# A change to a kernel

A Trainium2 kernel in raw Bass. Each change is traced through the code before it is run; then its result is given, and at the end why.

## The inputs

The reference program's inputs, by name, type and shape:

~~~text
x: float32 [2, 512, 128]
ctx_1024: float32 [2, 154, 128]
fside_Bx16xSxS2_0: float32 [2, 16, 512, 154]
fside_BxSxS2_0: float32 [2, 512, 154]
mask_BxS2_bk0: bool [2, 154]
mask_BxS2_ik0: int32 [2, 154]
g_xattn: float32 [4]
g_ffn: float32 [4]
L0_xattn_Wq: float32 [128, 1024]
L0_xattn_Wk: float32 [128, 1024]
L0_xattn_Wv: float32 [128, 1024]
L0_xattn_Wo: float32 [1024, 128]
L0_xattn_bo: float32 [128]
L0_ffn_router_w: float32 [32, 128]
L0_ffn_expert_weights: float32 [32, 128, 128]
L1_xattn_Wq: float32 [128, 128]
L1_xattn_bq: float32 [128]
L1_xattn_Wk: float32 [128, 128]
L1_xattn_bk: float32 [128]
L1_xattn_Wv: float32 [128, 128]
L1_xattn_bv: float32 [128]
L1_xattn_Wo: float32 [128, 128]
L1_xattn_bo: float32 [128]
L1_ffn_U1: float32 [128, 32]
L1_ffn_V1: float32 [32, 512]
L1_ffn_b1: float32 [512]
L1_ffn_U2: float32 [512, 32]
L1_ffn_V2: float32 [32, 128]
L1_ffn_b2: float32 [128]
L2_xattn_Wq: float32 [128, 128]
L2_xattn_bq: float32 [128]
L2_xattn_Wk: float32 [128, 128]
L2_xattn_bk: float32 [128]
L2_xattn_Wv: float32 [128, 128]
L2_xattn_bv: float32 [128]
L2_xattn_beta_risk: float32 []
L2_xattn_beta_prio: float32 []
L2_xattn_beta_impl: float32 []
L2_ffn_weight: float32 [128, 128]
L2_ffn_bias: float32 [128]
L3_xattn_q_w: float32 [128, 128]
L3_xattn_q_b: float32 [128]
L3_xattn_k_w: float32 [128, 128]
L3_xattn_k_b: float32 [128]
L3_xattn_v_w: float32 [128, 128]
L3_xattn_v_b: float32 [128]
L3_ffn_gate_w: float32 [16, 128]
L3_ffn_expert_bias: float32 [16]
L3_ffn_w1: float32 [16, 64, 128]
L3_ffn_b1: float32 [16, 64]
L3_ffn_w2: float32 [16, 128, 64]
L3_ffn_b2: float32 [16, 128]
L3_ffn_w3: float32 [16, 64, 128]
L3_ffn_b3: float32 [16, 64]
L3_ffn_sw1: float32 [128, 128]
L3_ffn_sb1: float32 [128]
L3_ffn_sw2: float32 [128, 128]
L3_ffn_sb2: float32 [128]
L3_ffn_sw3: float32 [128, 128]
L3_ffn_sb3: float32 [128]
~~~

## The kernel

This version passes the check below. Parts that the changes do not touch are left out, as marked.

~~~python
from contextlib import ExitStack
import concourse.bass as bass
from concourse import mybir
F32 = mybir.dt.float32
# ... lines 5 to 10 stand in the diff
AX = mybir.AxisListType
B, S, D, SK = 2, 512, 128, 154
KM, KR = 128, SK - 128
RR = 4 * KR
KP = 160
TILES = S // 128
HALVES = 16
HT = S
BR = 3
NP = 6
E0, E3 = 32, 16
# ... lines 22 to 24 left out
UNITS = {0: 8, 2: 16, 6: 16}
LAGS = {0: 3, 2: 2, 6: 2}
PARTS = [(0, 0), (0, 1), (1, 0), (1, 1), (0, 2), (2, 0), (1, 2)]
CR = 16 * len(PARTS) + 1
def kind(q):
    return KINDS[q // 2]
def layer(q):
    return q // 4
def steps(q, first, last):
    n_units, lag = UNITS[q // 2], LAGS[q // 2]
    pair0 = n_units // 2 - 1
    for k in range(first, last):
        if k < n_units:
            yield "scores", k
        if q // 2 == 0 and 2 <= k <= n_units + 1:
# ... lines 40 to 56 stand in the diff
    return steps(q, 0, 2)
def rest_steps(q, part):
    d = 2 if layer(q) == 0 else 3
# ... lines 60 to 62 left out
def rest_units(part):
    return (range(2, 5), range(5, 8), range(8, 16))[part]
def walk(head, tail, stats, turn, project, rest):
    for part in (stats, turn, project):
        part(0)
    for q in range(HALVES):
        head(q)
        if q > 0:
            tail(q - 1)
        for i, part in enumerate((stats, turn, project)):
            if q + 1 < HALVES:
                part(q + 1)
            rest(q, i)
    tail(HALVES - 1)
PREP = [("k", 1), ("v", 1, 0), ("v", 1, 1), ("k", 3), ("v", 3, 0), ("v", 3, 1), ("k", 2), ("v", 2, 0), ("v", 2, 1)]
def moe3_units(part):
    return (range(1, 3), range(3, 5), range(5, F3N - 1))[part]
def t_uses():
    keys = []
    for h in range(8):
        keys += [("k0", h), ("v0", h)]
    keys += [("a0", h) for h in range(8)]
    keys += [("vo", b, i) for b in range(B) for i in range(2)] + [("vr", b) for b in range(B)]
    def of_steps(q, events):
# ... lines 87 to 94 stand in the diff
        if kind(q) == "attn":
            of_steps(q, head_steps(q))
    def tail(q):
# ... lines 98 to 103 left out
    def project(q):
        if kind(q) in ("attn", "attn2") and q >= 2:
            keys.append(("q", q))
        elif kind(q) in ("moe0", "moe3"):
            keys.append(("logits", q))
        elif kind(q) == "lowrank":
            keys.append(("p1", q))
# ... lines 111 to 127 left out
def s_uses():
    keys = []
# ... lines 130 to 133 left out
def build(nc, t, out):
    T_USE = {key: (i % 2, i // 2) for i, key in enumerate(t_uses())}
    S_USE = {key: (i % 2, i // 2) for i, key in enumerate(s_uses())}
    P_KEYS = [(q, n) for q in range(HALVES) for n in range(UNITS[q // 2] if kind(q) == "attn" else
                                                           1 if kind(q) == "attn2" else 0)]
    P_USE = {key: i for i, key in enumerate(P_KEYS)}
# ... lines 140 to 146 stand in the diff
        def sb(name, shape, dt=F32):
            return ctx.enter_context(nc.sbuf_tensor(name, shape, dt))
        def ps(name, cols):
# ... lines 150 to 157 stand in the diff
        x = sb("x", [128, 8, D])
# ... lines 159 to 176 left out
        routerT = sb("routerT", [128, E0])
# ... lines 178 to 184 stand in the diff
        v1 = sb("v1", [32, 512])
# ... lines 186 to 196 stand in the diff
        vo_rem = keyed[:, 4608:5120].rearrange("p (b u d) -> p b u d", b=B, u=2)
        vm = {i: keyed[:, 640 * (i - 1):640 * (i - 1) + 1280].rearrange("p (b g c) -> p b g c", b=B, g=4)
              for i in (1, 3)}
        vr = {i: sb(f"vr{i}", [RR, B, 128]) for i in (1, 3)}
# ... lines 201 to 212 left out
        qT = sb("qT", [128, HT])
        parts = sb("parts", [128, 3, HT], BF16)
        left = sb("left", [128, HT])
# ... lines 216 to 219 left out
        rstd = sb("rstd", [128, TILES])
# ... lines 221 to 230 stand in the diff
        spare = sb("spare", [128, 4])
# ... lines 232 to 236 left out
        mult0, acc0 = (early[:, 2 * i:2 * i + 2].rearrange("p i h c -> p i (h c)") for i in range(2))
        red0 = sb("red0", [128, D])
        lg = sb("lg", [128, TILES, 32])
        lsel = sb("lsel", [128, TILES, 32])
# ... lines 241 to 246 stand in the diff
        gsum = sb("gsum", [128, 2, TILES])
# ... lines 248 to 262 left out
        psO = ps("psO", 512)
# ... lines 264 to 270 left out
        s_full, s_free = ([sem(f"s_{w}{i}") for i in range(2)] for w in ("full", "free"))
        m_full, m_free, o_full, o_free = (sem(n) for n in ("m_full", "m_free", "o_full", "o_free"))
# ... lines 273 to 285 left out
        split = sem("split")
        q_stacked = [sem(f"q_stacked{i}") for i in range(4)]
# ... lines 288 to 295 stand in the diff
        acc_first = sem("acc_first")
        mult_ready = sem("mult_ready")
        acc_added = sem("acc_added")
# ... lines 299 to 307 left out
        def t_bank(key):
            return psT[T_USE[key][0]]
# ... lines 310 to 313 left out
        def wait_t_full(eng, key):
            i, n = T_USE[key]
            eng.wait_ge(t_full[i], n + 1)
        def wait_t_read(eng, key):
            i, n = T_USE[key]
            eng.wait_ge(t_free[i], n + 1)
        def slot(q, n):
            return slot_view[:, S_USE[q, n][0]]
# ... lines 322 to 325 left out
        def wait_s_full(eng, q, n):
            i, k = S_USE[q, n]
            eng.wait_ge(s_full[i], k + 1)
        def wait_s_read(eng, q, n):
            i, k = S_USE[q, n]
            eng.wait_ge(s_free[i], k + 1)
        def wait_exp_done(eng, q, n):
            if layer(q) == 1:
                eng.wait_ge(bias_exp_done, BIAS_USE[q, n] + 1)
            elif kind(q) == "attn2":
                eng.wait_ge(exp_out, EXP_OUT[q])
            else:
                wait_s_read(eng, q, n)
        EXP_IN = {2: 1, 3: 2, 14: 3, 15: 4}
        EXP_OUT = {2: 1, 3: 2, 8: 3, 9: 4, 14: 5, 15: 6}
        STACKS = {("k", 1): 0, ("k", 3): 1, 4: 2, 5: 3, 12: 4, 13: 5}
# ... lines 342 to 355 left out
        def tile_of(q, n):
            return n // (UNITS[q // 2] // TILES), n % (UNITS[q // 2] // TILES)
# ... lines 358 to 378 left out
        def _(sp):
            def load(name, dst, src):
                sp.dma_start(dst, src).then_inc(loaded[name], 16)
# ... lines 382 to 415 left out
            def stack_queries(q):
# ... lines 417 to 419 left out
                if q >= 12:
                    wait_s_full(sp, q - 8, UNITS[6] - 1)
                src = t["parts"][:, :, :].rearrange("(a r) n c -> r a n c", r=16)
                for c, (part, _) in enumerate(PARTS):
                    sp.dma_start(qs[q % 2][16 * c:16 * c + 16, :, :], src[:, :, part, :]).then_inc(
# ... lines 425 to 432 left out
            for i in range(BR, 8):
                if i == BR + 2:
                    stack_queries(5)
                old = i - BR
# ... lines 437 to 443 stand in the diff
                sp.wait_ge(x_final, b + 1)
# ... lines 445 to 448 left out
        def _(pe):
            mm = nc.tensor.matmul
            def begin_t(key):
                wait_t_free(pe, key)
                return t_bank(key)
            def end_t(ins, key):
                ins.then_inc(t_full[T_USE[key][0]], 1)
            def prepare0():
                pe.wait_ge(loaded["const"], 16)
# ... lines 458 to 490 left out
            def prepare(key):
                bank = begin_t(key)
                i = key[1]
                wk, wv, bv = {1: (wk1, wv1, bv1), 2: (wk2, wv2, bv2), 3: (wk3, wv3, bv3)}[i]
                if key[0] == "k":
                    last = mm(bank[:, 0:B * KP], wk, ctx_all, start=True, stop=True)
                else:
                    b = key[2]
                    mm(bank[:, 0:128], ctxT[:, b, 0:KM], wv, start=True, stop=False)
                    mm(bank[:, 0:128], ones[0:1, :], bv, start=False, stop=True)
                    lhs = ctxT[:, b, KM:SK] if i == 2 else ctx_rem[:, b, :]
                    o = bank[0:lhs.shape[1], 128:256]
                    mm(o, lhs, wv, start=True, stop=False)
                    last = mm(o, ones[0:1, 0:lhs.shape[1]], bv, start=False, stop=True)
                end_t(last, key)
            def scores(q, n):
# ... lines 507 to 511 left out
                if i == 0:
                    for g in range(4):
                        last = mm(sl[:, g, 0:SK], xnT[b][:, tok], a0[:, 4 * u + g, b, 0:SK], start=True, stop=True)
                else:
                    for g in range(2):
# ... lines 517 to 534 stand in the diff
                if layer(q) == 0:
# ... lines 536 to 549 left out
            def values(q, p):
                b, i, nu = q % 2, layer(q), UNITS[q // 2] // TILES
                use = O_USE[q, p]
# ... lines 553 to 556 left out
                if use > 0:
                    pe.wait_ge(o_free, use)
                src = pT[:, use % 2]
                if i == 0:
                    for c in range(8):
                        mm(psO[:, 0:256], vo_main[:, b, c, :], src[:, c, :], start=c == 0, stop=False)
# ... lines 563 to 575 stand in the diff
                use = O_USE[q, p]
                bank = begin_t(key)
                pe.wait_ge(o_free, use + 1)
# ... lines 579 to 587 left out
            def run_steps(q, events):
                for what, n in events:
                    if what == "scores":
# ... lines 591 to 598 stand in the diff
                        finish(q, n)
            def tokens_major(key, lhs_of, rhs):
                bank = begin_t(key)
# ... lines 602 to 605 left out
            def expert_unit(q, n):
# ... lines 607 to 614 left out
                last.then_inc(s_full[S_USE[q, n][0]], 1)
            def lowrank_unit(q, n):
# ... lines 617 to 622 left out
                last.then_inc(s_full[S_USE[q, n][0]], 1)
            def moe3_unit(q, n):
                wait_s_free(pe, q, n)
                sl = slot(q, n)
                for g, w in enumerate((w1T, w3T)):
                    last = mm(sl[:, 2 * g:2 * g + 2, :].rearrange("p g c -> p (g c)"), w[:, n, :], xnT[q % 2][:, :],
                              start=True, stop=True)
                last.then_inc(s_full[S_USE[q, n][0]], 1)
# ... lines 631 to 637 stand in the diff
                    pe.wait_ge(o_free, O_USE[q, 0])
                else:
                    wait_t_read(pe, ("gb", q, n))
                src = h3[:, 0, :] if n == 0 else hg[:, n % 2, :]
                last = mm(psO[:, :], w2T[:, n, :], src, start=n == 0, stop=n == F3N - 1)
                last.then_inc(o_full if n == F3N - 1 else y_done, 1)
            def project(q):
                b, k = q % 2, kind(q)
                pe.wait_ge(xnT_ready, q + 1)
                if k in ("attn", "attn2") and q >= 2:
                    key = ("q", q)
                    bank = begin_t(key)
                    w = {1: wq1, 2: wq2, 3: wq3}[layer(q)]
                    end_t(mm(bank[:, :], w, xnT[b][:, :], start=True, stop=True), key)
                elif k in ("moe0", "moe3"):
                    if q == 2:
                        pe.wait_ge(loaded["routerT"], 16)
                    if q == 14:
                        pe.wait_ge(loaded["gate3T"], 16)
                    tokens_major(("logits", q), lambda tt: xnT[b][:, 128 * tt:128 * tt + 128],
                                 (routerT if k == "moe0" else gate3T)[:, :])
                elif k == "lowrank":
                    if q == 6:
                        for n in ("u1", "v1", "u2", "v2b"):
                            pe.wait_ge(loaded[n], 16)
                    key = ("p1", q)
                    bank = begin_t(key)
                    end_t(mm(bank[0:32, :], u1[:, :], xnT[b][:, :], start=True, stop=True), key)
# ... lines 666 to 702 left out
            def rest(q, part):
# ... lines 704 to 740 left out
                elif k == "moe3":
                    if part == 0:
                        moe3_out(q, 0)
                        key = ("gates", q)
# ... lines 745 to 752 stand in the diff
                        gate_spread(q, 1)
# ... lines 754 to 757 left out
            def tail(q):
# ... lines 759 to 764 left out
                elif k == "attn2":
                    wait_t_read(pe, ("main", q))
                    wait_t_read(pe, ("rem", q))
# ... lines 768 to 791 left out
        def _(dve):
            v = nc.vector
            chain = [0]
            def tick(ins):
                chain[0] += 1
                ins.then_inc(dve_done, 1)
            def settle():
                dve.wait_ge(dve_done, chain[0])
            def link(ins):
                tick(ins)
                settle()
            def copy(dst, src):
                return v.tensor_copy(dst, src)
            def free_t(ins, key):
                ins.then_inc(t_free[T_USE[key][0]], 1)
# ... lines 807 to 873 left out
            def maxima(q, n):
# ... lines 875 to 878 left out
                if layer(q) == 1:
# ... lines 880 to 882 left out
                    use = BIAS_USE[q, n]
                    if use >= 2:
                        dve.wait_ge(bias_exp_done, use - 1)
                    part = bias1[:, (TILES * b + tt) % BR, 4 * u:4 * u + 4, :]
                    v.tensor_tensor(scores_sb[:, use % 2, :, :], src, part, ALU.add).then_inc(
                        s_free[S_USE[q, n][0]], 1)
                    src = scores_sb[:, use % 2, :, :]
                    wait_s_read(dve, q, n)
                v.tensor_reduce(negmax[:, ring, :], src, AX.X, ALU.max, negate=True).then_inc(max_ready, 1)
            def reciprocals(q, n):
# ... lines 893 to 916 stand in the diff
                        copy_turned(nc.vector, copy, q, n)
                    elif what == "finish":
                        t0 = TILES * (q % 2) + 2 * n
                        add_to_x(q, ("fin", q, n), range(t0, t0 + 2), 256)
            def gating(q):
                first = kind(q) == "moe0"
                ne = E0 if first else E3
# ... lines 924 to 954 left out
                else:
                    link(v.tensor_scalar(e, e, 1.0, None, ALU.add))
                    link(v.reciprocal(e, e))
                link(v.tensor_tensor(e, e, hit[:, 0, :, 0:ne], ALU.mult))
                if not first:
# ... lines 960 to 967 stand in the diff
                tile = TILES * (q % 2) + tt
                wait_s_full(dve, q, n)
                w = gate[:, q % 2, tt, 8 * part:8 * part + 8].rearrange("p (g e) -> p g e", g=4)
                src = slot(q, n).rearrange("p g (e d) -> p g e d", e=2)
                w = w.unsqueeze(3).broadcast_to([128, 4, 2, 128])
                if part == 0:
                    if tile >= 2:
                        dve.wait_ge(acc_read, tile - 1)
                    dst, done = acc0[:, tile % 2, :], s_free[S_USE[q, n][0]]
                else:
                    m = 3 * tile + part - 1
                    if m >= 2:
# ... lines 980 to 985 stand in the diff
                settle()
                v.tensor_reduce(red0[:, :], acc0[:, tile % 2, :].rearrange("p (e d) -> p d e", e=8), AX.X,
                                ALU.add).then_inc(acc_read, 1)
# ... lines 989 to 992 left out
            def quantise(src, scale, tmp, dst, sig):
# ... lines 994 to 997 left out
                v.tensor_tensor(dst, tmp[0], tmp[1], ALU.subtract).then_inc(sig, 1)
            def project(q):
                k = kind(q)
# ... lines 1001 to 1010 stand in the diff
                b, k = q % 2, kind(q)
                if k == "attn":
# ... lines 1013 to 1019 stand in the diff
                        dve.wait_ge(loaded["phi"], 16)
                    sc = scores_sb[:, q % 2, :, :]
                    v.scalar_tensor_tensor(sc, phi[:, TILES * b:TILES * b + TILES, :], coef[:, 1:2],
                                           slot(q, 0)[:, :, 0:SK], ALU.mult, ALU.add).then_inc(
# ... lines 1024 to 1028 left out
            def moe3_hidden(q, n):
                use = (q - 14) * F3N + n
                wait_s_full(dve, q, n)
                dve.wait_ge(silu_ready, use + 1)
# ... lines 1033 to 1038 left out
                v.scalar_tensor_tensor(dst.rearrange("p (g c) -> p g c", g=2), slot(q, n)[:, 2:4, :], b3,
                                       a1[:, use % 2, :].rearrange("p (g c) -> p g c", g=2),
                                       ALU.add, ALU.mult).then_inc(s_free[S_USE[q, n][0]], 1)
# ... lines 1042 to 1048 left out
                elif n == 2 and q == 15:
                    dve.wait_ge(o_full, O_USE[14, 0] + 1)
                free_t(v.tensor_tensor(hg[:, n % 2, :], dst, t_bank(key)[:, :], ALU.mult), key)
            def rest(q, part):
                b, k = q % 2, kind(q)
                if k == "attn":
# ... lines 1055 to 1063 stand in the diff
                    free_t(v.tensor_copy(pT[:, 0, 0:2, :].rearrange("p a c -> p (a c)"), t_bank(key)[:, :]), key)
                elif q == 10 and part == 2:
# ... lines 1066 to 1075 left out
                    v.tensor_scalar(am2[:, 2:4], ident[0:2, 0:2], am2[:, 0:1], None, ALU.mult).then_inc(am_ready, 1)
# ... lines 1077 to 1094 left out
            def tail(q):
                b, k = q % 2, kind(q)
                half = range(TILES * b, TILES * b + TILES)
# ... lines 1098 to 1103 stand in the diff
                    wait_t_full(dve, key)
                    xs = x[:, half.start:half.stop, :]
                    free_t(v.scalar_tensor_tensor(xs.rearrange("p t d -> p (t d)"), t_bank(key)[:, :], fsc[:, 6:7],
# ... lines 1107 to 1109 left out
                elif k == "moe3":
# ... lines 1111 to 1115 left out
                    v.scalar_tensor_tensor(xs, t_bank(key)[:, :], tg[:, s:s + 1], xs, ALU.mult,
                                           ALU.add).then_inc(x_final, 1)
# ... lines 1118 to 1126 left out
        def _(act):
            a = nc.scalar.activation
            def copy(dst, src):
                return a(dst, src, ACT.Copy)
            def free_t(ins, key):
                ins.then_inc(t_free[T_USE[key][0]], 1)
            def load(name, dst, src):
                act.dma_start(dst, src).then_inc(loaded[name], 16)
# ... lines 1135 to 1160 left out
            def prepare(key):
                wait_t_full(act, key)
                bank, i = t_bank(key), key[1]
                if key[0] == "k":
                    if i == 2:
                        last = a(kT2[:, :, :].rearrange("p b k -> p (b k)"), bank[:, 0:B * KP], ACT.Identity, bias=bk2)
                    else:
                        if i == 3:
                            act.wait_ge(split, 1)
                        last = a(left[:, 0:B * SK].rearrange("p (b k) -> p b k", b=B),
                                 bank[:, 0:B * KP].rearrange("p (b k) -> p b k", b=B)[:, :, 0:SK],
                                 ACT.Identity, bias=bk1 if i == 1 else bk3)
                else:
                    b = key[2]
                    if i == 2:
                        copy(v2m[:, b, :], bank[:, 0:128])
                        last = copy(v2r[:, b, :], bank[0:KR, 128:256])
                    else:
                        copy(vm[i][:, b, :, :].rearrange("p g (u c) -> p g u c", u=4)[:, :, :, 0:8],
                             bank[:, 0:128].rearrange("p (g u d) -> p g u d", g=4, u=4))
                        for g in range(4):
                            last = a(vr[i][:, b, :].rearrange("p (u c) -> p u c", u=4)[:, :, 8 * g:8 * g + 8],
                                     bank[0:RR, 128:256].rearrange("p (u c) -> p u c", u=4)[:, :, 8 * g:8 * g + 8],
                                     ACT.Copy, scale=rmask[0:RR, g:g + 1])
                free_t(last, key)
            def turn(q):
                key = ("ln", q)
                wait_t_full(act, key)
                copy(xnT[q % 2][:, :], t_bank(key)[:, :]).then_inc(xnT_ready, 1)
                act.wait_ge(xnT_ready, q + 1)
                free_t(copy(spare[:, 0:1], t_bank(key)[:, 0:1]), key)
            def exps(q, n):
                ring = P_USE[q, n] % NP
                if P_USE[q, n] >= NP:
                    old = P_KEYS[P_USE[q, n] - NP]
                    wait_t_full(act, ("t", *old) if kind(old[0]) == "attn" else ("rem", old[0]))
                act.wait_ge(max_ready, P_USE[q, n] + 1)
                if layer(q) == 1:
                    src = scores_sb[:, BIAS_USE[q, n] % 2, :, :]
                elif kind(q) == "attn2":
# ... lines 1201 to 1214 stand in the diff
                    last.then_inc(exp_out, 1)
                else:
                    last.then_inc(s_free[S_USE[q, n][0]], 1)
            def run_steps(q, events):
                for what, n in events:
                    if what == "scores":
# ... lines 1221 to 1235 stand in the diff
                        a(oT[:, use % 2, :], psO[:, 0:256], ACT.Identity, bias=bo0).then_inc(o_free, 1)
            def gate_exp(q):
                act.wait_ge(exp_in, EXP_IN[q])
# ... lines 1239 to 1244 stand in the diff
                if use >= 2:
                    wait_s_read(act, q if n >= 2 else q - 1, n - 2 if n >= 2 else n - 2 + F3N)
                b1 = sb1 if n == 0 else eb1[:, n - 1:n]
                a(a1[:, use % 2, :].rearrange("p (g c) -> p g c", g=2), slot(q, n)[:, 0:2, :], ACT.Silu,
                  bias=b1).then_inc(silu_ready, 1)
            def project(q):
                if kind(q) in ("moe0", "moe3"):
                    gate_exp(q)
                elif kind(q) == "lowrank":
                    key = ("p1", q)
                    wait_t_full(act, key)
                    free_t(copy(p1, t_bank(key)[0:32, :]), key)
            def head(q):
                k = kind(q)
                if k == "attn":
# ... lines 1260 to 1265 stand in the diff
                k = kind(q)
                if k == "attn":
                    run_steps(q, tail_steps(q))
                elif k == "moe3":
                    silu(q, F3N - 1)
                    act.wait_ge(o_full, O_USE[q, 0] + 1)
                    a(oT3, psO[:, :], ACT.Identity, bias=sb2).then_inc(o_free, 1)
            def rest(q, part):
# ... lines 1274 to 1285 stand in the diff
                        for c in range(2):
                            ins = a(hidden[:, 2 * n + c, :].rearrange("p (g c) -> p g c", g=2),
                                    slot(q, n)[:, 2 * c:2 * c + 2, :], ACT.Gelu_apprx_tanh,
                                    bias=fb1[:, 2 * n + c:2 * n + c + 1])
                            ins.then_inc(hidden_ready, 1)
                        act.wait_ge(hidden_ready, (q - 6) * 4 + 2 * n + 2)
                        copy(spare[:, 2:3], slot(q, n)[:, 0, 0:1]).then_inc(s_free[S_USE[q, n][0]], 1)
# ... lines 1293 to 1299 left out
                elif k == "moe3":
                    if part == 0:
# ... lines 1302 to 1308 stand in the diff
            walk(head, tail, lambda q: None, turn, project, rest)
        @block.gpsimd
        def _(pool):
# ... lines 1312 to 1316 left out
            def link(ins):
# ... lines 1318 to 1334 stand in the diff
                p = probs[:, i % NP, :, :]
                g.tensor_tensor(p, p, rsums[:, i % NP, :].unsqueeze(1).broadcast_to([128, SK, 4]),
                                ALU.mult).then_inc(probs_ready, 1)
# ... lines 1338 to 1341 left out
            def stats_of(q):
                pool.wait_ge(eps_added, q + 1)
                g.tensor_tensor(rstd[:, :], vareps[:, :], expo[:, :], ALU.pow).then_inc(rstd_ready, 1)
            def add_quarters(q, first, last):
# ... lines 1346 to 1352 stand in the diff
                    wait_s_read(pool, q, n)
                    if m > 0:
                        pool.wait_ge(acc_added, m)
                    g.tensor_tensor(acc0[:, tile % 2, :], acc0[:, tile % 2, :], mult0[:, m % 2, :],
                                    ALU.add).then_inc(acc_added, 1)
            def head(q):
# ... lines 1359 to 1365 left out
            def tail(q):
                if kind(q) == "attn":
                    run_steps(q, tail_steps(q))
                elif q == 3:
# ... lines 1370 to 1379 stand in the diff
                elif kind(q) == "moe0":
                    if q == 2 and part == 0:
                        pool.wait_ge(o_full, O_USE[1, 1] + 1)
                        g.memset(vm[1][:, :, :, :], 0.0)
                        g.memset(ks[3][:, :, :, :], 0.0)
                        g.memset(vm[3][:, :, :, :], 0.0).then_inc(zeroed, 1)
                    units = rest_units(part)
                    add_quarters(q, units.start, units.stop)
# ... lines 1388 to 1399 stand in the diff
    from concourse.bass_utils import run_bass_kernel_spmd
    i = {k: np.asarray(v) for k, v in inputs.items()}
# ... lines 1402 to 1404 left out
    ctx_pad[:, :, :SK] = i["ctx_1024"].transpose(2, 0, 1)
    const = np.concatenate([
# ... lines 1407 to 1416 stand in the diff
    arrays = {
        "const": const, "pair_sel": pair_sel, "ctxT": ctx_pad,
# ... lines 1419 to 1443 left out
        "w1T": hidden_major(i["L3_ffn_w1"], i["L3_ffn_sw1"]),
# ... lines 1445 to 1451 stand in the diff
    t = {k[3:]: nc.dram_tensor(k, v.shape, mybir.dt.from_np(v.dtype), kind="ExternalInput").ap()
         for k, v in arrays.items()}
    t["parts"] = nc.dram_tensor("parts_scratch", (128, 3, HT), BF16, kind="Internal").ap()
# ... lines 1455 to 1458 left out
~~~

## The check

Each version is built for the chip and then run in the instruction-level simulator with its race detector on. The run must end, and the outputs must be finite and agree with the reference within bounds. A version can fail by a data race, a semaphore race, a deadlock, NaN or inf, wrong values, a read of memory that it has not written, or a refusal by the build. The simulator fills memory that was never written with NaN and refuses most reads of bytes that still belong to an earlier tile.

## Change 1, to the kernel above

~~~diff
--- before.py
+++ after.py
@@ -5,6 +5,7 @@
 BF16 = mybir.dt.bfloat16
 I32 = mybir.dt.int32
 U32 = mybir.dt.uint32
+U16 = mybir.dt.uint16
 U8 = mybir.dt.uint8
 ALU = mybir.AluOpType
 ACT = mybir.ActivationFunctionType
@@ -40,17 +41,11 @@
             yield "normalise", k - 2
         if k >= lag:
             yield "transpose", k - lag
-        if q // 2 > 0 and k in (pair0 + 2, n_units + 1):
-            yield "sums", int(k == n_units + 1)
-        if q // 2 > 0 and k == pair0 + 3:
-            yield "expand", 0
         if k == pair0 + 5:
             yield "values", 0
         if k == pair0 + 7:
             yield "finish", 0
     if last == n_units + lag:
-        if q // 2 > 0:
-            yield "expand", 1
         yield "values", 1
         yield "finish", 1
 def head_steps(q):
@@ -87,8 +82,6 @@
         for what, n in events:
             if what == "transpose":
                 keys.append(("t", q, n))
-            if what == "expand":
-                keys.extend([("rt", q, n), ("rx", q, n)])
             if what == "finish":
                 keys.append(("fin", q, n))
     def head(q):
@@ -140,7 +133,6 @@
     M_USE = {key: i for i, key in enumerate((q, tt) for q in range(HALVES) if kind(q) == "attn" for tt in range(TILES))}
     O_KEYS = [(q, p) for q in range(HALVES) if kind(q) == "attn" for p in range(2)] + [(q, 0) for q in (14, 15)]
     O_USE = {key: i for i, key in enumerate(O_KEYS)}
-    PAIR_USE = {key: i for i, key in enumerate((q, p) for q in (4, 5, 12, 13) for p in range(2))}
     P_READY = {8: 17, 9: 18}
     BIAS_USE = {key: i for i, key in enumerate((q, n) for q in (4, 5) for n in range(16))}
     with ExitStack() as ctx:
@@ -150,8 +142,9 @@
             return ctx.enter_context(nc.psum_tensor(name, [128, cols], F32))
         def sem(name):
             return ctx.enter_context(nc.semaphore(name))
-        const = sb("const", [128, 584])
-        head_sel = const[0:16, 456:584]
+        const = sb("const", [128, 616])
+        head_ones = const[:, 456:584].rearrange("p (g c) -> p g c", g=4)
+        rem_ones = const[:, 584:616]
         rmask = const[:, 452:456]
         ident, dmask, iota32, iota16, ones = (const[:, 0:128], const[:, 128:132], const[:, 132:260],
                                               const[:, 260:324], const[:, 324:452])
@@ -178,7 +171,7 @@
         experts = sb("experts", [128, E0 * D])
         w_exp0 = experts[:, :].rearrange("p (e d) -> p e d", e=E0)
         w1T, w3T, w2T = (experts[:, 1152 * i:1152 * i + 1152].rearrange("p (n c) -> p n c", n=F3N) for i in range(3))
-        gT = experts[0:E3, 3456:3456 + HT]
+        gT = experts[0:3 * E3, 3456:3456 + HT]
         sq = sb("sq", [128, 12, D])
         wq1, wk1, wv1, wo1, wq2, wk2, wv2, w_fp8, wq3, wk3, wv3 = (sq[:, i, :] for i in range(11))
         u1 = sb("u1", [128, 32])
@@ -186,11 +179,12 @@
         u2 = sb("u2", [128, 4, 32])
         v2b = sb("v2b", [33, D])
         gate3T = sb("gate3T", [128, E3])
-        b2_exp = sb("b2_exp", [E3, D])
+        b2_exp = sb("b2_exp", [3 * E3, D])
         bias1 = sb("bias1", [128, BR, 16, SK])
         phi = sb("phi", [128, 8, SK])
         phi_flat = phi[:, :, :].rearrange("p t k -> p (t k)")
-        pair_sel = phi_flat[0:E3, 0:E3 // 2 * 128].rearrange("p (n c) -> p n c", n=E3 // 2)
+        pair_sel = phi_flat[0:3 * E3, 0:E3 // 4 * 128].bitcast(BF16).rearrange("p (n c) -> p n c", n=E3 // 2)
+        gT_b = phi_flat[0:3 * E3, 512:512 + HT // 2].bitcast(BF16)
         keyed = sb("keyed", [128, 4 * 8 * KP])
         a0 = keyed[:, 0:2560].rearrange("p (h b k) -> p h b k", h=8, b=B)
         vo_main = keyed[:, 2560:4608].rearrange("p (b h d) -> p b h d", b=B, h=8)
@@ -221,10 +215,7 @@
         probs = sb("probs", [128, NP, SK, 4])
         negmax = sb("negmax", [128, NP, 4])
         sums = sb("sums", [128, NP, 4])
-        pair_sums = sb("pair_sums", [128, 2, 2, 16])
-        pair_rsums = sb("pair_rsums", [128, 2, 2, 16])
-        rT = sb("rT", [16, 256])
-        rexp = sb("rexp", [128, 2, 256])
+        rexp = sb("rexp", [128, 256])
         rsums = sb("rsums", [128, NP, 4])
         pT = sb("pT", [128, 2, 20, 256])
         oT = sb("oT", [128, 2, 256])
@@ -241,6 +232,8 @@
         ex = sb("ex", [128, TILES, 32])
         hit = sb("hit", [128, 2, TILES, 32])
         gate = sb("gate", [128, 2, TILES, 32])
+        gate_parts = sb("gate_parts", [128, 2, TILES, 3 * E3])
+        part_b = sb("part_b", [128, TILES, E3], BF16)
         top8 = sb("top8", [128, TILES, 8])
         idx8 = sb("idx8", [128, TILES, 8], U32)
         idxf = sb("idxf", [128, TILES, 2])
@@ -288,8 +281,6 @@
         k_stacked = {i: sem(f"k_stacked{i}") for i in (1, 3)}
         ones_set = sem("ones_set")
         parts_saved = sem("parts_saved")
-        sums_ready = sem("sums_ready")
-        rexp_ready = sem("rexp_ready")
         exp_in = sem("exp_in")
         exp_out = sem("exp_out")
         gate_ready = sem("gate_ready")
@@ -437,7 +428,7 @@
                 wait_s_read(sp, 4 + old // TILES, 4 * (old % TILES) + 3)
                 load_bias(i)
             sp.wait_ge(am_ready, 1)
-            load("pair_sel", pair_sel, t["pair_sel"])
+            load("pair_sel", pair_sel.bitcast(U16), t["pair_sel"])
             stack_queries(12)
             stack_queries(13)
             for b in range(B):
@@ -517,18 +508,6 @@
                         last = mm(sl[:, 2 * g:2 * g + 2, 0:SK], qs[b][0:CR, 2 * u + g, tok],
                                   ks[i][0:CR, 2 * u + g, :, SK * b:SK * b + SK], start=True, stop=True)
                 last.then_inc(s_full[S_USE[q, n][0]], 1)
-            def expand(q, p):
-                use = O_USE[q, p]
-                key = ("rt", q, p)
-                bank = begin_t(key)
-                pe.wait_ge(sums_ready, PAIR_USE[q, p] + 1)
-                for c in range(2):
-                    last = nc.tensor.transpose(bank[0:16, 128 * c:128 * c + 128], pair_rsums[:, use % 2, c, :], ident)
-                end_t(last, key)
-                wait_t_read(pe, key)
-                key = ("rx", q, p)
-                bank = begin_t(key)
-                end_t(mm(bank[:, 0:256], head_sel, rT[:, :], start=True, stop=True), key)
             def turn_probs(q, n):
                 tt, u = tile_of(q, n)
                 key = ("t", q, n)
@@ -563,13 +542,16 @@
                     for u in range(2):
                         last = mm(psO[:, 0:256], vo_rem[0:RR, b, u, :], src[0:RR, 8 + u, :], start=False, stop=u == 1)
                 else:
-                    for g in range(4):
+                    for c, main, rem in ((0, vm[i][:, b], vr[i][:, b]), (256, None, None)):
+                        for g in range(4):
+                            for u in range(nu):
+                                w = head_ones[:, g, :] if main is None else main[:, u, 32 * g:32 * g + 32]
+                                mm(psO[32 * u:32 * u + 32, c:c + 256], w, src[:, 4 * u + g, :],
+                                   start=g == 0, stop=False, skip_group_check=True)
                         for u in range(nu):
-                            mm(psO[32 * u:32 * u + 32, 0:256], vm[i][:, b, u, 32 * g:32 * g + 32],
-                               src[:, 4 * u + g, :], start=g == 0, stop=False, skip_group_check=True)
-                    for u in range(nu):
-                        last = mm(psO[32 * u:32 * u + 32, 0:256], vr[i][:, b, 32 * u:32 * u + 32],
-                                  src[0:RR, 4 * nu + u, :], start=False, stop=True, skip_group_check=True)
+                            w = rem_ones[0:RR, :] if rem is None else rem[:, 32 * u:32 * u + 32]
+                            last = mm(psO[32 * u:32 * u + 32, c:c + 256], w, src[0:RR, 4 * nu + u, :],
+                                      start=False, stop=True, skip_group_check=True)
                 last.then_inc(o_full, 1)
             def finish(q, p):
                 key = ("fin", q, p)
@@ -591,8 +573,6 @@
                         scores(q, n)
                     elif what == "transpose":
                         turn_probs(q, n)
-                    elif what == "expand":
-                        expand(q, n)
                     elif what == "values":
                         values(q, n)
                     elif what == "finish":
@@ -631,7 +611,7 @@
             def gate_spread(q, n):
                 key = ("gb", q, n)
                 bank = begin_t(key)
-                end_t(mm(bank[:, :], pair_sel[:, n - 1, :], gT, start=True, stop=True), key)
+                end_t(mm(bank[:, :], pair_sel[:, n - 1, :], gT_b, start=True, stop=True), key)
             def moe3_out(q, n):
                 if n == 0:
                     wait_s_read(pe, q, 0)
@@ -745,8 +725,8 @@
                         bank = begin_t(key)
                         pe.wait_ge(gate_ready, q - 14 + 3)
                         for tt in range(TILES):
-                            last = nc.tensor.transpose(bank[0:E3, 128 * tt:128 * tt + 128], gate[:, q % 2, tt, 0:E3],
-                                                       ident)
+                            last = nc.tensor.transpose(bank[0:3 * E3, 128 * tt:128 * tt + 128],
+                                                       gate_parts[:, q % 2, tt, :], ident)
                         end_t(last, key)
                         wait_t_read(pe, key)
                         mm(psO[:, :], b2_exp[:, :], gT, start=False, stop=False)
@@ -893,24 +873,17 @@
                 ring = P_USE[q, n] % NP
                 wait_exp_done(dve, q, n)
                 v.reciprocal(rsums[:, ring, :], sums[:, ring, :]).then_inc(rsum_ready, 1)
-            def pair_reciprocals(q, p):
-                nu = UNITS[q // 2] // TILES
-                wait_exp_done(dve, q, (p + 1) * 2 * nu - 1)
-                use = O_USE[q, p]
-                v.reciprocal(pair_rsums[:, use % 2], pair_sums[:, use % 2]).then_inc(sums_ready, 1)
             def scale_values(q, p):
                 use = O_USE[q, p]
                 dve.wait_ge(o_full, use + 1)
-                dve.wait_ge(rexp_ready, PAIR_USE[q, p] + 1)
-                v.tensor_tensor(oT[:, use % 2, :], psO[:, 0:256], rexp[:, use % 2, :], ALU.mult).then_inc(o_free, 1)
+                link(v.reciprocal(rexp[:, :], psO[:, 256:512]))
+                v.tensor_tensor(oT[:, use % 2, :], psO[:, 0:256], rexp[:, :], ALU.mult).then_inc(o_free, 1)
             def run_steps(q, events):
                 for what, n in events:
                     if what == "scores":
                         maxima(q, n)
                     elif what == "normalise":
                         reciprocals(q, n)
-                    elif what == "sums":
-                        pair_reciprocals(q, n)
                     elif what == "values" and layer(q) > 0:
                         scale_values(q, n)
                     elif what == "transpose":
@@ -960,8 +933,18 @@
                     link(v.tensor_reduce(gsum[:, 0, :], e, AX.X, ALU.add))
                     link(v.tensor_scalar(gsum[:, 0, :], gsum[:, 0, :], 1e-10, None, ALU.add))
                 link(v.reciprocal(gsum[:, 1, :], gsum[:, 0, :]))
-                v.tensor_tensor(g, e, gsum[:, 1, :].unsqueeze(2).broadcast_to([128, TILES, ne]),
-                                ALU.mult).then_inc(gate_ready, 1)
+                last = v.tensor_tensor(g, e, gsum[:, 1, :].unsqueeze(2).broadcast_to([128, TILES, ne]), ALU.mult)
+                if not first:
+                    link(last)
+                    parts_of = gate_parts[:, q % 2].rearrange("p t (i e) -> p t i e", i=3)
+                    for i in range(2):
+                        link(v.tensor_copy(part_b[:, :, :], g))
+                        tick(v.tensor_copy(parts_of[:, :, i, :], part_b[:, :, :]))
+                        rest_of = parts_of[:, :, 2, :] if i == 1 else g
+                        last = v.tensor_tensor(rest_of, g, part_b[:, :, :], ALU.subtract)
+                        if i == 0:
+                            link(last)
+                last.then_inc(gate_ready, 1)
                 dve.wait_ge(gate_ready, {2: 1, 3: 2, 14: 3, 15: 4}[q])
             def weigh(q, n):
                 tt, part = n // 4, n % 4
@@ -980,6 +963,13 @@
                         dve.wait_ge(acc_added, m - 1)
                     dst, done = mult0[:, m % 2, :], s_free[S_USE[q, n][0]]
                 v.tensor_tensor(dst.rearrange("p (g e d) -> p g e d", g=4, e=2), src, w, ALU.mult).then_inc(done, 1)
+            def add_last(q, tt):
+                tile = TILES * (q % 2) + tt
+                m = 3 * tile + 2
+                dve.wait_ge(acc_added, m)
+                wait_s_read(dve, q, 4 * tt + 3)
+                v.tensor_tensor(acc0[:, tile % 2, :], acc0[:, tile % 2, :], mult0[:, m % 2, :],
+                                ALU.add).then_inc(acc_added, 1)
             def sum_experts(q, tt):
                 tile = TILES * (q % 2) + tt
                 dve.wait_ge(acc_added, 3 * tile + 3)
@@ -1001,10 +991,16 @@
                 if k in ("attn", "attn2") and q >= 2:
                     key = ("q", q)
                     wait_t_full(dve, key)
-                    if q in (5, 13):
-                        dve.wait_ge(split, STACKS[q])
                     bias, dim = {1: (bq1, 8.0), 2: (bq2, 128.0), 3: (bq3, 8.0)}[layer(q)]
                     free_t(v.tensor_scalar(qT[:, :], t_bank(key)[:, :], bias, dim ** -0.5, ALU.add, ALU.mult), key)
+                    if q in STACKS:
+                        wait_t_read(dve, key)
+                        dve.wait_ge(parts_saved, 16 * STACKS[q])
+                        link(v.tensor_copy(parts[:, 0, :], qT[:, :]))
+                        link(v.tensor_tensor(left[:, :], qT[:, :], parts[:, 0, :], ALU.subtract))
+                        link(v.tensor_copy(parts[:, 1, :], left[:, :]))
+                        v.tensor_tensor(parts[:, 2, :], left[:, :], parts[:, 1, :],
+                                        ALU.subtract).then_inc(split, 1)
                 elif k in ("moe0", "moe3"):
                     gating(q)
             def head(q):
@@ -1013,7 +1009,6 @@
                     run_steps(q, head_steps(q))
                 elif k == "moe0":
                     weigh(q, 0)
-                    weigh(q, 1)
                 elif k == "attn2":
                     wait_s_full(dve, q, 0)
                     if q == 8:
@@ -1055,9 +1050,14 @@
                     run_steps(q, rest_steps(q, part))
                 elif k == "moe0":
                     for n in rest_units(part):
-                        weigh(q, n)
+                        if n % 4 != 1:
+                            weigh(q, n)
+                        if n % 4 == 0:
+                            add_last(q, n // 4 - 1)
                         if n % 4 == 2 and n > 4:
                             sum_experts(q, n // 4 - 1)
+                    if q == 3 and part == 2:
+                        add_last(q, TILES - 1)
                 elif k == "attn2" and part == 0:
                     key = ("main", q)
                     wait_t_full(dve, key)
@@ -1098,6 +1098,8 @@
                 if k == "attn":
                     run_steps(q, tail_steps(q))
                 elif k == "moe0":
+                    if q == 2:
+                        add_last(q, TILES - 1)
                     sum_experts(q, TILES - 1)
                 elif k == "fp8":
                     key = ("fin", q)
@@ -1201,14 +1203,12 @@
                     src = scores_sb[:, q % 2, :, :]
                 else:
                     src = slot(q, n)
-                if kind(q) == "attn" and layer(q) > 0:
-                    tt, u = tile_of(q, n)
-                    totals = pair_sums[:, O_USE[q, tt // 2] % 2, tt % 2, 4 * u:4 * u + 4]
-                else:
-                    totals = sums[:, ring, :]
                 for g in range(4):
-                    last = a(probs[:, ring, :, g], src[:, g, 0:SK], ACT.Exp, bias=negmax[:, ring, g:g + 1],
-                             accum_out=totals[:, g:g + 1])
+                    if kind(q) == "attn" and layer(q) > 0:
+                        last = a(probs[:, ring, :, g], src[:, g, 0:SK], ACT.Exp, bias=negmax[:, ring, g:g + 1])
+                    else:
+                        last = a(probs[:, ring, :, g], src[:, g, 0:SK], ACT.Exp, bias=negmax[:, ring, g:g + 1],
+                                 accum_out=sums[:, ring, g:g + 1])
                 if layer(q) == 1:
                     last.then_inc(bias_exp_done, 1)
                 elif kind(q) == "attn2":
@@ -1221,15 +1221,6 @@
                         exps(q, n)
                     elif what == "transpose":
                         copy_turned(nc.scalar, copy, q, n)
-                    elif what == "expand":
-                        key = ("rt", q, n)
-                        wait_t_full(act, key)
-                        free_t(copy(rT[:, :], t_bank(key)[0:16, 0:256]), key)
-                        key = ("rx", q, n)
-                        wait_t_full(act, key)
-                        copy(rexp[:, O_USE[q, n] % 2, :], t_bank(key)[:, 0:256]).then_inc(rexp_ready, 1)
-                        act.wait_ge(rexp_ready, PAIR_USE[q, n] + 1)
-                        free_t(copy(spare[:, 3:4], t_bank(key)[:, 0:1]), key)
                     elif what == "values" and layer(q) == 0:
                         use = O_USE[q, n]
                         act.wait_ge(o_full, use + 1)
@@ -1239,6 +1230,19 @@
                 ne = E0 if q < 4 else E3
                 a(ex[:, :, 0:ne], lsel[:, :, 0:ne] if q < 4 else lg[:, :, 0:ne], ACT.Exp,
                   scale=1.0 if q < 4 else -1.0).then_inc(exp_out, 1)
+            def weigh(q, n):
+                tt = n // 4
+                tile = TILES * (q % 2) + tt
+                m = 3 * tile
+                wait_s_full(act, q, n)
+                act.wait_ge(gate_ready, q - 1)
+                if m >= 2:
+                    act.wait_ge(acc_added, m - 1)
+                src = slot(q, n).rearrange("p g c -> p (g c)")
+                for e in range(8):
+                    last = a(mult0[:, m % 2, 128 * e:128 * e + 128], src[:, 128 * e:128 * e + 128], ACT.Copy,
+                             scale=gate[:, q % 2, tt, 8 + e:9 + e])
+                last.then_inc(s_free[S_USE[q, n][0]], 1)
             def silu(q, n):
                 use = (q - 14) * F3N + n
                 wait_s_full(act, q, n)
@@ -1260,6 +1264,8 @@
                     run_steps(q, head_steps(q))
                 elif k == "attn2":
                     exps(q, 0)
+                elif k == "moe0":
+                    weigh(q, 1)
                 elif q == 6:
                     a(q1[32:33, :], xnT[0][32:33, :], ACT.Identity, scale=0.0, bias=1.0)
             def tail(q):
@@ -1274,12 +1280,16 @@
                 k = kind(q)
                 if k == "attn":
                     run_steps(q, rest_steps(q, part))
-                elif q == 2:
-                    if part == 0:
+                elif k == "moe0":
+                    if q == 2 and part == 0:
                         act.wait_ge(consts_ready, 1)
                         act.wait_ge(zeroed, 2)
-                    for key in PREP[3 * part:3 * part + 3]:
-                        prepare(key)
+                    todo = PREP[3 * part:3 * part + 3] if q == 2 else []
+                    for n in rest_units(part):
+                        if n % 4 == 1:
+                            weigh(q, n)
+                        if todo:
+                            prepare(todo.pop(0))
                 elif k == "lowrank" and part == 0:
                     for n in range(2):
                         wait_s_full(act, q, n)
@@ -1302,7 +1312,8 @@
                         silu(q, 0)
                         key = ("gates", q)
                         wait_t_full(act, key)
-                        free_t(copy(gT, t_bank(key)[0:E3, :]), key)
+                        copy(gT_b, t_bank(key)[0:3 * E3, :])
+                        free_t(copy(gT, t_bank(key)[0:3 * E3, :]), key)
                     for n in moe3_units(part):
                         silu(q, n)
             prepare0()
@@ -1318,17 +1329,15 @@
                 chain[0] += 1
                 ins.then_inc(pool_done, 1)
                 pool.wait_ge(pool_done, chain[0])
-            def split_parts(src, n, key):
+            def split_keys(i):
+                n = B * SK
+                if i == 3:
+                    pool.wait_ge(parts_saved, 16)
                 rem = left[:, 0:n]
-                if STACKS[key] > 0:
-                    pool.wait_ge(parts_saved, 16 * STACKS[key])
-                link(g.tensor_copy(parts[:, 0, 0:n], src))
-                for i in range(1, 3):
-                    link(g.tensor_tensor(rem, src if i == 1 else rem, parts[:, i - 1, 0:n], ALU.subtract))
-                    ins = g.tensor_copy(parts[:, i, 0:n], rem)
-                    if i == 1:
-                        link(ins)
-                ins.then_inc(split, 1)
+                link(g.tensor_copy(parts[:, 0, 0:n], rem))
+                link(g.tensor_tensor(rem, rem, parts[:, 0, 0:n], ALU.subtract))
+                link(g.tensor_copy(parts[:, 1, 0:n], rem))
+                g.tensor_tensor(parts[:, 2, 0:n], rem, parts[:, 1, 0:n], ALU.subtract).then_inc(split, 1)
             def normalise(q, n):
                 i = P_USE[q, n]
                 pool.wait_ge(rsum_ready, P_READY.get(q, i + 1))
@@ -1346,7 +1355,7 @@
                 for n in range(first, last):
                     tt, part = n // 4, n % 4
                     tile = TILES * (q % 2) + tt
-                    if part == 0:
+                    if part in (0, 3):
                         continue
                     m = 3 * tile + part - 1
                     wait_s_read(pool, q, 4 * tt)
@@ -1370,10 +1379,6 @@
                     pool.wait_ge(acc_read, 2 * TILES)
                     g.memset(qs[1][96:128, :, :], 1.0).then_inc(ones_set, 1)
                     pool.wait_ge(ones_set, 2)
-            def project(q):
-                if q in STACKS:
-                    wait_t_read(pool, ("q", q))
-                    split_parts(qT[:, :], HT, q)
             def rest(q, part):
                 if kind(q) == "attn":
                     run_steps(q, rest_steps(q, part))
@@ -1388,12 +1393,12 @@
                     if q == 2 and part < 2:
                         i = 2 * part + 1
                         wait_t_read(pool, ("k", i))
-                        split_parts(left[:, 0:B * SK], B * SK, ("k", i))
+                        split_keys(i)
                     if q == 3 and part == 2:
                         pool.wait_ge(acc_added, 24)
                         g.memset(qs[0][96:128, :, :], 1.0).then_inc(ones_set, 1)
                         pool.wait_ge(ones_set, 1)
-            walk(head, tail, stats_of, lambda q: None, project, rest)
+            walk(head, tail, stats_of, lambda q: None, lambda q: None, rest)
 def kernel(**inputs):
     import numpy as np
     import concourse.bacc as bacc
@@ -1407,10 +1412,11 @@
         np.eye(128), (np.arange(128)[:, None] % 32 // 8 == np.arange(4)[None, :]),
         np.tile(np.arange(E0), (128, TILES)), np.tile(np.arange(E3), (128, TILES)), np.ones((128, 128)),
         np.arange(128)[:, None] % 4 == np.arange(4)[None, :],
-        np.arange(128)[:, None] == np.arange(128)[None, :] // 8],
+        np.tile(np.arange(128) // 32 == np.arange(128) % 32 // 8, (128, 1)),
+        np.arange(128)[:, None] % 4 == np.arange(32)[None, :] // 8],
         axis=1).astype(np.float32)
-    pair_sel = (np.arange(E3)[:, None, None] == 2 * np.arange(E3 // 2)[None, :, None]
-                + np.arange(128)[None, None, :] // 64).astype(np.float32)
+    pair_sel = ((np.arange(3 * E3)[:, None, None] % E3 == 2 * np.arange(E3 // 2)[None, :, None]
+                 + np.arange(128)[None, None, :] // 64) * 0x3F80).astype(np.uint16)
     def hidden_major(w, shared):
         both = np.concatenate([shared[None], w.reshape(E3 // 2, 128, 128)])
         return both.transpose(2, 0, 1)
@@ -1445,7 +1451,7 @@
         "w3T": hidden_major(i["L3_ffn_w3"], i["L3_ffn_sw3"]),
         "w2T": np.concatenate([i["L3_ffn_sw2"].T[None],
                                i["L3_ffn_w2"].transpose(0, 2, 1).reshape(E3 // 2, 128, D)]).transpose(1, 0, 2),
-        "b2_exp": i["L3_ffn_b2"],
+        "b2_exp": np.tile(i["L3_ffn_b2"], (3, 1)),
     }
     arrays = {f"in_{k}": np.ascontiguousarray(v) for k, v in arrays.items()}
     nc = bacc.Bacc("TRN2", target_bir_lowering=False, num_devices=1)
~~~

### Trace

1. Hunks in order.
- U16 added. Step events "sums" and "expand" go, and with them T keys `rt`/`rx`, `PAIR_USE`, `expand`, `pair_reciprocals`, `sums_ready`, `rexp_ready`, `pair_sums`, `rT`.
- `const` grows to 616 columns: `head_ones`, `rem_ones`.
- `gT` and `b2_exp` take 48 partitions. `pair_sel` and `gT_b` become bf16 in `phi_flat`.
- `rexp` becomes single; `gate_parts` and `part_b` are new.
- `values` adds softmax sums in `psO[:, 256:512]`; `scale_values` inverts them.
- Gate spread uses bf16 parts.
- Query splitting moves from Pool to DVE; `split_keys` stays on Pool.
- moe0: part 1 weighing moves to ACT, and the part 3 add moves to DVE (`add_last`).
- `exps` loses `accum_out` for layers 1 and 3. Host arrays follow.

2. Constants. The columns are 128+4+128+64+128+4 = 456, +128 = 584, +32 = 616, which equals the tile. `head_ones[:, g, c]` is column 32g+c, and the host gives `arange//32 == arange%32//8`, so it is 1 where c//8 = g. `rem_ones[p, c]` is 1 where p%4 = c//8, the same row rule as `rmask`. Closed.

3. Do the sums land on the partitions of their heads? ACT writes V at offset 40g' in a 160-wide block, and `main[:, u, 32*g:32*g+32]` sees it at 8g. Head 4u+g thus sits on partitions 32u+8g to 32u+8g+7. `head_ones` picks the same eight columns. The remainder has RR = 104 = 26·4 rows, with head index p%4, as in `vr`. With nu = 4 all 128 partitions receive a positive sum, so the reciprocal meets no zero.

4. Two groups in one PSUM bank: does the second `start` damage the first? In `for c, main, rem`, all of c = 0 finishes, remainder included, before c = 256 begins. By the Trainium skill's PSUM page, the first matmul's flag clears bits, not data, over the bank in the written quadrants. Columns 0:256 receive no later accumulating write, so they survive. Within c = 256, g = 0 starts once per quadrant u and later g add. The width is 512 fp32, one bank. Closed.

5. `rexp` is now single. DVE waits `o_full, use + 1`, links the reciprocal, then multiplies with `then_inc(o_free, 1)`. The next `values` waits `pe.wait_ge(o_free, use)`, so the next reciprocal follows the last read. The multiply has one PSUM tensor input (`psO`) and one in SBUF. Closed.

6. Removed waits: every waiter on `sums_ready` and `rexp_ready` in the printed code goes with its increment. The `rt` and `rx` keys leave `t_uses` as well as PE and ACT, so bank counts agree. `exps` still writes `sums` for the kinds that read it.

7. Gate parts. i = 0: `part_b` = bf16(g), linked; copied to part 0 under `tick`; g becomes g − `part_b`, and `link(last)` settles all of these. i = 1: `part_b` again, part 1, then part 2 = g − `part_b`, with `gate_ready`. Could `part_b` be overwritten under the ticked copy? The i = 0 link waits the whole chain. Part 1's copy precedes the signalling instruction on VectorE, a strict FIFO by the skill's tensor-engine page; completion in that order is what the ticked copy needs, and `copy(v2m...)` before `last` uses the same form on ACT. Three bf16 parts carry about 24 bits, so the sum restores g.

8. Shapes. The transpose of `[128, 48]` goes to `bank[0:48, ...]`; ACT reads just those partitions. `gT` is 3456+512 = 3968 ≤ 4096 columns. `pair_sel` is 512 fp32 = 1024 bf16 = 8·128; `gT_b` is columns 512:768 = 512 bf16; `phi_flat` has 1232. 0x3F80 is bf16 1.0, and rows repeat modulo 16, so the matmul adds the three parts. `b2_exp` tiled three times against `gT` also sums them. Both operands of the spread are bf16. The pair_sel DMA is uint16 on both sides, so no cast is needed.

9. `gT_b` reuse at q = 15: ACT writes it after `wait_t_full` of ("gates", 15), whose transposes follow q = 14's spreads on PE. Matmuls complete in program order. Its region of `phi` was last read by DVE well before, and the pair_sel load, which waits `am_ready`, covers other columns. Closed.

10. moe0, mult0 slots m%2. Tile 0: ACT writes m = 0, DVE m = 1 and 2. DVE n = 3 (m = 2) waits `acc_added` ≥ 1, Pool's add of m = 0. At n = 4 DVE runs `add_last(q, 0)`, waiting ≥ 2, Pool's m = 1; it makes 3. ACT n = 5 (m = 3) waits ≥ 2, the reader of slot 1 in m = 1. Pool m = 3 waits ≥ 3. Increments are a strict chain across Pool and DVE, so no wait can be met by the wrong one. Middle, n = 12: `add_last(2)` waits 8, from Pool's n = 10. End of q = 2: DVE `tail(2)` adds m = 11, making 12. ACT `head(3)` with m = 12 needs only 11, which Pool made at n = 14.

11. Does q = 3 deadlock? Pool waits `acc_added` 24 in rest(3, 2) to set ones in `qs[0]`, and DVE head(4) needs the queries stacked. `if q == 3 and part == 2: add_last(q, TILES - 1)` supplies 24 before head(4); tail(3) does not repeat it. DVE's wait of 23 comes from Pool's n = 14 in the same part, before Pool's wait of 24. No cycle.

12. `s_free` now comes from ACT and DVE on one semaphore. PE refills a slot only after the previous free, so increments are serial. ACT reads `gate` after `gate_ready` ≥ q−1 (1, then 2), columns 8 to 15, the experts of part 1.

13. Could ACT's interleaving block PE? ACT part 1 does weigh(5) before prepare(("k", 3)). PE's order of units and prepares is in left-out lines. Part 0 has no weigh. An order with all three prepares first would block; the printed lines do not show one. Open, with no evidence against.

14. Query split on DVE. `wait_t_read` orders the qT write; `parts_saved` ≥ 32, 48, 64, 80 for q = 4, 5, 12, 13 says the previous store has landed. At q = 5 DVE needs stack 4 stored, ahead of the bias loop's `stack_queries(5)`; SP's waits there are on q = 4 units 3 and 7, which do not need project(5). At q = 13, `stack_queries(12)` follows `am_ready` and split 5. `left` was last read by Pool's split 2, implied by `parts_saved` 32. On Pool, `split_keys(3)` waits 16, and ACT's rewrite of `left` waits `split` ≥ 1, signalled by the last reader. Closed.

15. Space: +128 −512 −1024 −1024 +1536 +128 bytes, a net shrink.

16. No printed line yields a fault. The riskiest new access is ACT's write of `mult0`, shared with DVE writers and two adders; `act.wait_ge(acc_added, m - 1)` with the serial chain closes it. The residual risk is the unseen PE order of step 13 and the acceptance of the bitcasts. A pass is forecast.

Verdict before the run: it passes the check (chance of passing: 80 in 100).

### Result

The version passed the check.

## Why change 1 passed

A near version deadlocked:

~~~text
DeadlockException: Deadlock detected!
simulate(): machine quiescent with 10 timeline(s) still parked — deadlock:
  Core 0: PE waits for SP, SP waits for PL, PL waits for DVE, DVE waits for PE.
  Core 0: PE is stuck at I-755 (EventSemaphore, just before kernel.py:508): q_stacked0 (Sem160) is 0 and must be >= 112. SP I-118 (DMACopy, kernel.py:415) would add 16, but SP is stuck at it; 6 more instructions would add to it.
  Core 0: SP is stuck at I-118 (DMACopy, kernel.py:415): ones_set (Sem166) is 0 and must be >= 1. PL I-4746 (Memset, kernel.py:1396) would add 1, but PL is stuck at it; 1 more instruction would add to it.
[cut]
~~~

From that version to this one:

~~~diff
--- before.py
+++ after.py
@@ -1057,4 +1057,6 @@
                         if n % 4 == 2 and n > 4:
                             sum_experts(q, n // 4 - 1)
+                    if q == 3 and part == 2:
+                        add_last(q, TILES - 1)
                 elif k == "attn2" and part == 0:
                     key = ("main", q)
@@ -1097,5 +1099,6 @@
                     run_steps(q, tail_steps(q))
                 elif k == "moe0":
-                    add_last(q, TILES - 1)
+                    if q == 2:
+                        add_last(q, TILES - 1)
                     sum_experts(q, TILES - 1)
                 elif k == "fp8":
~~~

The change could most easily have broken at tile 7, the last of the two moe0 halves. Pool's `pool.wait_ge(acc_added, 24)` stands in `rest(3, 2)`, and its 24th increment now comes from DVE: `add_last` uses m = 3·7 + 2 = 23, so it waits for 23 and makes 24. In `walk`, `head(4)` is issued before `tail(3)`.

The two hunks of the near diff decide it. `if q == 3 and part == 2:` issues that add at the end of `rest(3, 2)`, and `if q == 2:` keeps `tail(3)` from repeating it. DVE's wait for 23 is met by Pool's n = 14, issued before Pool's own wait.

The near version added only in `tail`. DVE was then inside `head(4)`, needing PE's scores. Its message shows PE waiting for `q_stacked0` to reach 112 (seven increments of 16), SP for `ones_set`, and Pool at the memset that follows the wait for 24; it says "PL waits for DVE, DVE waits for PE". The add that Pool needed stood behind `head(4)`. The rule comes from the code and the message: an engine's stream cannot reach an increment that lies behind a wait depending on it.

For q = 2 the add may stay in `tail(2)`: DVE's `head(3)` is only `weigh(3, 0)`, whose waits (PE's unit and `acc_read`) do not depend on the count of 12.

The trace in hindsight. Step 11 decided it: it names the wait for 24, its DVE source and the need to come before `head(4)`, the cycle the near run shows. 

The pass settles, for the simulator, step 13's doubt about PE's order of prepares and the acceptance of the bitcasts. Step 7's ticked copy rests on a guess: FIFO issue on VectorE is stated by the Trainium skill, but completion in that order is not; the chip is not run. Step 14 rests partly on left-out lines, in which SP's stores would have to wait for `split`, and step 9 on the unseen order between the last reads of `phi` and ACT's write.

To carry over. When an accumulation step moves to another engine, find every wait for its final count and check that the new engine issues that step before any of its own waits that depend, through other engines, on that count. In a software-pipelined walk, check whether the next half's `head` comes before this half's `tail`.
